# Rescheduling of the second batch's attention stage: q1 transposes, context rounding, column and row sums, and LayerNorm statistics across all engines

A Trainium2 kernel in raw Bass, reviewed for correctness before it was run.

## The reference

~~~python
import numpy as np
import jax
import jax.numpy as jnp
def _softmax(x, axis=-1):
    return jax.nn.softmax(x, axis=axis)
def _gelu(x):
    return jax.nn.gelu(x, approximate=True)
def _silu(x):
    return jax.nn.silu(x)
def _sigmoid(x):
    return jax.nn.sigmoid(x)
def _layernorm(x, axis=-1, eps=1e-05):
    m = jnp.mean(x, axis=axis, keepdims=True)
    v = jnp.var(x, axis=axis, keepdims=True)
    return (x - m) / jnp.sqrt(v + eps)
def _scatter_add(tgt, idx, src, axis=0):
    return tgt.at[idx].add(src)
def _segment_sum(src, seg, n):
    return jax.ops.segment_sum(src, seg, n)
kernel_name = 'mk_flamingo_gated_d1_seqx_r4_0bcec6'
def setup_inputs(seed: int=0):
    np.random.seed(seed)
    _w = jnp.asarray
    def _rec_inputs():
        import jax
        import jax.numpy as jnp
        _rk = jax.random.key(seed)
        x = -0.000125 + 0.9999 * jax.random.normal(jax.random.fold_in(_rk, 1), (2, 512, 1024), jnp.float32)
        _lenS = 512 - jax.random.randint(jax.random.fold_in(_rk, 7), (2,), 0, max(1, 512 // 4) + 1, jnp.int32)
        _lenS2 = 1024 - jax.random.randint(jax.random.fold_in(_rk, 8), (2,), 0, max(1, 1024 // 4) + 1, jnp.int32)
        _ctx_4096P = jax.random.normal(jax.random.fold_in(_rk, 11), (2, 16, 1024), jnp.float32)
        _ctx_4096c = jax.random.dirichlet(jax.random.fold_in(_rk, 511), 0.3 * jnp.ones((16,), jnp.float32), (2, 1024))
        _ctx_4096t = jnp.einsum('bsk,bkd->bsd', _ctx_4096c, _ctx_4096P)
        _ctx_4096t = _ctx_4096t * jax.lax.rsqrt(jnp.mean(jnp.square(_ctx_4096t)) + 1e-12) * 0.953939
        ctx_4096 = -5.72187e-05 + 0.999849 * (_ctx_4096t + 0.3 * jax.random.normal(jax.random.fold_in(_rk, 611), (2, 1024, 1024), jnp.float32))
        _g = jax.random.normal(jax.random.fold_in(_rk, 9001), (2, 1), jnp.float32)
        _g = jnp.sign(_g) * jnp.maximum(jnp.abs(_g), 1.0) + (_g == 0) * 1.0
        g_xattn = _g[0]
        g_ffn = _g[1]
        return (x, ctx_4096, g_xattn, g_ffn)
    x, ctx_4096, g_xattn, g_ffn = _rec_inputs()
    def _L0_xattn_setup():
        import jax, jax.numpy as jnp
        import numpy as np
        QMIN = 0.0
        QMAX = 255.0
        def fake_quant(x, scale, zp):
            s = scale.reshape(())
            z = zp.reshape(())
            q = jnp.clip(jnp.round(x / s + z), QMIN, QMAX)
            return (q - z) * s
        key = jax.random.key(seed)
        k1, k2 = jax.random.split(key)
        B, M, K, N = (4, 512, 1024, 1024)
        x1 = jax.random.normal(k1, (B, M, K), dtype=jnp.float32)
        x2 = jax.random.normal(k2, (B, K, N), dtype=jnp.float32)
        x1_scale = jnp.full((1,), 8.0 / 255.0, dtype=jnp.float32)
        x1_zp = jnp.full((1,), 128.0, dtype=jnp.float32)
        x2_scale = jnp.full((1,), 8.0 / 255.0, dtype=jnp.float32)
        x2_zp = jnp.full((1,), 128.0, dtype=jnp.float32)
        return {'x1': x1, 'x2': x2, 'x1_scale': x1_scale, 'x1_zp': x1_zp, 'x2_scale': x2_scale, 'x2_zp': x2_zp}
    _L0_xattn_all = _L0_xattn_setup()
    _L0_xattn_in = {k: v for k, v in _L0_xattn_all.items() if k in ('x1_scale', 'x1_zp', 'x2_scale', 'x2_zp')}
    del _L0_xattn_all
    def _L0_ffn_setup():
        import jax, jax.numpy as jnp
        import numpy as np
        B, S, D, O, E, R = (4, 512, 1024, 1024, 8, 16)
        SCALING = 32.0 / 16.0
        MAX_THRESHOLD = 0.125
        key = jax.random.key(seed)
        ks = jax.random.split(key, 8)
        return {'x': jax.random.normal(ks[0], (B, S, D), jnp.float32), 'W_base': jax.random.normal(ks[1], (O, D), jnp.float32) * (1.0 / np.sqrt(D)), 'b_base': jax.random.normal(ks[2], (O,), jnp.float32) * 0.02, 'W_gate': jax.random.normal(ks[3], (E, D), jnp.float32) * (1.0 / np.sqrt(D)), 'W_thr': jax.random.normal(ks[4], (D,), jnp.float32) * (1.0 / np.sqrt(D)), 'b_thr': jax.random.normal(ks[5], (1,), jnp.float32) * 0.02, 'A_w': jax.random.normal(ks[6], (E, R, D), jnp.float32) * (1.0 / np.sqrt(D)), 'B_w': jax.random.normal(ks[7], (E, O, R), jnp.float32) * (1.0 / np.sqrt(R))}
    _L0_ffn_all = _L0_ffn_setup()
    _L0_ffn_in = {k: v for k, v in _L0_ffn_all.items() if k in ('W_base', 'b_base', 'W_gate', 'W_thr', 'b_thr', 'A_w', 'B_w')}
    del _L0_ffn_all
    return {'x': x, 'ctx_4096': ctx_4096, 'g_xattn': g_xattn, 'g_ffn': g_ffn, 'L0_xattn_x1_scale': _L0_xattn_in['x1_scale'], 'L0_xattn_x1_zp': _L0_xattn_in['x1_zp'], 'L0_xattn_x2_scale': _L0_xattn_in['x2_scale'], 'L0_xattn_x2_zp': _L0_xattn_in['x2_zp'], 'L0_ffn_W_base': _L0_ffn_in['W_base'], 'L0_ffn_b_base': _L0_ffn_in['b_base'], 'L0_ffn_W_gate': _L0_ffn_in['W_gate'], 'L0_ffn_W_thr': _L0_ffn_in['W_thr'], 'L0_ffn_b_thr': _L0_ffn_in['b_thr'], 'L0_ffn_A_w': _L0_ffn_in['A_w'], 'L0_ffn_B_w': _L0_ffn_in['B_w']}
def reference(x, ctx_4096, g_xattn, g_ffn, L0_xattn_x1_scale, L0_xattn_x1_zp, L0_xattn_x2_scale, L0_xattn_x2_zp, L0_ffn_W_base, L0_ffn_b_base, L0_ffn_W_gate, L0_ffn_W_thr, L0_ffn_b_thr, L0_ffn_A_w, L0_ffn_B_w):
    import jax
    import jax.numpy as jnp
    def _L0_xattn_ref(x1, x2, x1_scale, x1_zp, x2_scale, x2_zp):
        import jax, jax.numpy as jnp
        import numpy as np
        QMIN = 0.0
        QMAX = 255.0
        def fake_quant(x, scale, zp):
            s = scale.reshape(())
            z = zp.reshape(())
            q = jnp.clip(jnp.round(x / s + z), QMIN, QMAX)
            return (q - z) * s
        q1 = fake_quant(x1, x1_scale, x1_zp)
        q2 = fake_quant(x2, x2_scale, x2_zp)
        return jnp.matmul(q1, q2)
    def _L0_ffn_ref(x, W_base, b_base, W_gate, W_thr, b_thr, A_w, B_w):
        import jax, jax.numpy as jnp
        import numpy as np
        B, S, D, O, E, R = (4, 512, 1024, 1024, 8, 16)
        SCALING = 32.0 / 16.0
        MAX_THRESHOLD = 0.125
        base = jnp.einsum('bsd,od->bso', x, W_base) + b_base
        xf = x.reshape(-1, D)
        gate = jax.nn.softmax(xf @ W_gate.T, axis=-1)
        thr = jax.nn.sigmoid(xf @ W_thr + b_thr[0]) * MAX_THRESHOLD
        adapted = gate - thr[:, None]
        selected = (adapted >= 0).astype(x.dtype)
        w = adapted * selected
        wsum = jnp.sum(w, axis=-1, keepdims=True)
        wsum = jnp.where(wsum == 0, jnp.ones_like(wsum), wsum)
        w = w / wsum
        h = jnp.einsum('nd,erd->ner', xf, A_w)
        moe = jnp.einsum('ner,ne,eor->no', h, w, B_w) * SCALING
        return base + moe.reshape(base.shape)
    x = x + jnp.tanh(g_xattn[0]) * _L0_xattn_ref(_layernorm(x, axis=-1), ctx_4096, L0_xattn_x1_scale, L0_xattn_x1_zp, L0_xattn_x2_scale, L0_xattn_x2_zp)
    x = x + jnp.tanh(g_ffn[0]) * _L0_ffn_ref(_layernorm(x, axis=-1), L0_ffn_W_base, L0_ffn_b_base, L0_ffn_W_gate, L0_ffn_W_thr, L0_ffn_b_thr, L0_ffn_A_w, L0_ffn_B_w)
    return x
_drawn_inputs = setup_inputs
def setup_inputs(seed=0):
    import zlib
    import numpy as np
    out = dict(_drawn_inputs(seed))
    spreads = {}
    factors = {'L0_ffn_b_base': 62.626, 'L0_ffn_W_thr': 24.161}
    for name, (base, spread) in spreads.items():
        noise = np.random.default_rng([zlib.crc32(name.encode()), seed]).standard_normal(out[name].shape)
        drawn = base * np.exp(spread * noise) if base else spread * noise
        out[name] = jnp.asarray(drawn.astype(out[name].dtype))
    for name, factor in factors.items():
        out[name] = (out[name] * factor).astype(out[name].dtype)
    return out
~~~

## The kernel before

This version passed the check below.

Parts that the change does not touch are left out, as marked.

~~~python
from contextlib import ExitStack
import concourse.bass as bass
from concourse import mybir
F32 = mybir.dt.float32
F32R = mybir.dt.float32r
BF16 = mybir.dt.bfloat16
FP16 = mybir.dt.float16
ALU = mybir.AluOpType
ACT = mybir.ActivationFunctionType
AX = mybir.AxisListType
P = 128
ROUND = 12582912.0
QMAX = 255.0
CENTRE = 128.0
EPS = 1e-5
SCALING = 2.0
MAX_THRESHOLD = 0.125
def gated_block(nc, x, ctx_in, g_x, g_f, x1_scale, x1_zp, x2_scale, x2_zp,
                W_base, b_base, W_gate, W_thr, b_thr, A_w, B_w, out):
    B, S, D = x.shape
    O = W_base.shape[0]
    E, R, _ = A_w.shape
    assert E * R == P and O == D
    KT = D // P
    MT = S // P
    T = B * MT
    H = 512
    NH = D // H
    KH = KT // NH
    CPH = KT // 2
    CPB = NH * CPH
    G = P + E + 1
    GP = G + G % 2
    WC = GP + O
    NP = 3
    step = -(-WC // (2 * NP)) * 2
    piece = [(i * step, min((i + 1) * step, WC)) for i in range(NP)]
    outp = [(max(GP - a, 0), max(a - GP, 0), b - max(a, GP)) for a, b in piece]
    NS = 6
    NW = 3
    A1_AFTER = 3
    WH = O // P // NH
    chunks = [("ctx", c) for c in range(CPB)] + [("A", 0), ("gates", 0)]
    chunks += [("W", o) for o in range(O // P)] + [("B", 0)]
    chunks += [("ctx", c) for c in range(CPB, B * CPB)]
    slot_of = {key: n % NS for n, key in enumerate(chunks)}
    turn_of = {key: n // NS + 1 for n, key in enumerate(chunks)}
    early = [("A", 0, 0), ("A", 0, 1), ("gates", 0, 0)] + [("W", o, i) for o in range(2) for i in range(NH)]
    late = [("W", o, i) for o in range(2, O // P) for i in range(NH)] + [("B", 0, 0), ("B", 0, 1)]
    flips = [("q1", t) for t in range(MT)] + [("rows", 0), ("cols", 0, 0), ("cols", 0, 1)] + early
    flips += late[:3] + [("ln", 0, 0), ("ln", 0, 1)] + late[3:6]
    for t in range(T):
        if t == A1_AFTER:
            flips += [("rows", 1), ("cols", 1, 1)]
        if t == 0:
            flips += late[6:10]
        if t + 1 < T:
            flips += [("ln", t + 1, 0), ("ln", t + 1, 1)]
        if t == 0:
            flips += late[10:12]
        if t + 2 == A1_AFTER:
            flips += [("q1", MT), ("q1", MT + 1)]
        if t + 1 == A1_AFTER:
            flips += [("cols", 1, 0)]
        flips += [("hw", t, 0)]
        if t == 0:
            flips += late[12:]
        if t + 2 == A1_AFTER:
            flips += [("q1", MT + 2), ("q1", MT + 3)]
    flip_no = {key: n for n, key in enumerate(flips)}
    flip_bank_of, before_in_bank, last_in_bank = {}, {}, {}
    n_alternate = 0
    for n, key in enumerate(flips):
        if key in early:
            i = (5, 0, 7)[early.index(key) % 3]
        elif key in late:
            i = (0, 7, 5, 3, 4, 5, 3, 4, 5, 3, 4, 5, 3, 4)[late.index(key)]
        elif key[0] == "q1" and key[1] >= MT:
            i = 1 + key[1] % 2
        else:
            i = 6 + n_alternate % 2
            n_alternate += 2 if key[0] == "rows" else 1
        flip_bank_of[key] = i
        before_in_bank[key] = last_in_bank.get(i)
        last_in_bank[i] = key
    copies = [k for k in flips if k[0] == "q1"]
    reads = [k for k in flips if k[0] != "q1"]
    split_keys = [k for k in reads if k[0] not in ("rows", "cols")]
    copy_no = {key: n for n, key in enumerate(copies)}
    read_no = {key: n for n, key in enumerate(reads)}
    split_no = {key: n for n, key in enumerate(split_keys)}
# ... lines 92 to 95 left out
    with es:
        def sb(name, shape, dt=F32):
            return es.enter_context(nc.sbuf_tensor(name, shape, dt))
        def sem(name):
            return es.enter_context(nc.semaphore(name))
# ... lines 101 to 103 left out
        work = sb("work", [P, NW, D])
        q1 = sb("q1", [P, 2, D], BF16)
        q1T = sb("q1T", [P, KT, S], BF16)
        WTh = sb("WTh", [P, KT, WC], F32R)
# ... lines 108 to 130 left out
        bank = [es.enter_context(nc.psum_tensor(f"bank{i}", [P, H], F32)) for i in range(8)]
        S1, Z1, S2, Z2, GX, GF, BT_ = [prm[:, i:i + 1] for i in range(7)]
        (R1, R2, TGX, TGF, SS, CA, D1, D1C, RROW, BROW, NBT, Z1D, D2) = [con[:, i:i + 1] for i in range(13)]
        s_scales = sem("s_scales")
        s_param = sem("s_param")
# ... lines 136 to 154 left out
        flip_read = sem("flip_read")
        q1T_copied = sem("q1T_copied")
        prod_ready = sem("prod_ready")
        x1_part = sem("x1_part")
# ... lines 159 to 187 left out
        def _(sp):
# ... lines 189 to 225 left out
            for t in range(T):
                b, m = t // MT, t % MT
                if t < T - 1:
                    sp.wait_ge(out_part, NP * (t + 1))
                    sp.dma_start(out[b, m * P:(m + 1) * P, :], xs[:, t, :]).then_inc(s_stored, 16)
                else:
                    for i, (_, c, n) in enumerate(outp):
                        sp.wait_ge(out_part, NP * t + i + 1)
                        sp.dma_start(out[b, m * P:(m + 1) * P, c:c + n], xs[:, t, c:c + n]).then_inc(s_stored, 16)
            sp.wait_ge(s_stored, 16 * (T - 1 + NP))
        def arrived(eng, key):
            eng.wait_ge(slot_loaded[slot_of[key]], 16 * turn_of[key])
        def split_views(key):
# ... lines 239 to 242 left out
            if kind == "ln":
                j = n % 2
                cols = slice(i * H, (i + 1) * H)
                return src[:, :], lnTh[:, j, cols], lnTl[:, j, cols]
            if kind == "B":
                v = [t_[:, :].rearrange("k (p j) -> k j p", j=8)[:, 4 * i:4 * i + 4, :] for t_ in (BTh, BTl)]
# ... lines 249 to 258 left out
        def _(pool):
            n_step = [0]
            def link(ins):
                n_step[0] += 1
                ins.then_inc(pool_step, 1)
                pool.wait_ge(pool_step, n_step[0])
            link(nc.gpsimd.memset(idf[:, :], 0.0))
            link(nc.gpsimd.affine_select(out=idf[:, :], in_=idf[:, :], compare_op=ALU.not_equal, fill=1.0,
                                         base=0, pattern=[[-1, P]], channel_multiplier=1))
            nc.gpsimd.tensor_copy(idb[:, :], idf[:, :]).then_inc(s_ident, 1)
            nc.gpsimd.memset(ones_b[:, :], 1.0).then_inc(s_ident, 1)
            nc.gpsimd.memset(ones_h[:, :], 1.0).then_inc(s_ident, 1)
            link(nc.gpsimd.memset(mhalf[:, :], -0.5))
            if GP > G:
                nc.gpsimd.memset(WTh[:, :, G:GP].bitcast(F32), 0.0).then_inc(s_ident, 1)
                nc.gpsimd.memset(WTl[:, :, G:GP].bitcast(F32), 0.0).then_inc(s_ident, 1)
            def ln_coefs(i, t):
                pool.wait_ge(moments[i], t + 1)
                mean, var = mv[:, i, t, 0:1], mv[:, i, t, 1:2]
                ve, y, c, scale, bias = [cf[:, i, t, n:n + 1] for n in range(5)]
                link(nc.gpsimd.tensor_scalar(ve, var, EPS, None, ALU.add))
                link(nc.gpsimd.tensor_tensor(scale if i else y, ve, mhalf[:, :], ALU.pow))
                if i == 0:
                    link(nc.gpsimd.tensor_tensor(scale, y, R1, ALU.mult))
                    link(nc.gpsimd.tensor_tensor(c, mean, scale, ALU.mult))
                    nc.gpsimd.tensor_tensor(bias, Z1, c, ALU.subtract).then_inc(coefs[i], 1)
                else:
                    link(nc.gpsimd.tensor_tensor(c, mean, scale, ALU.mult))
                    nc.gpsimd.tensor_scalar(bias, c, -1.0, None, ALU.mult).then_inc(coefs[i], 1)
            n_add = [0]
            def sum_k(c):
                b, h, k2 = c // CPB, c % CPB // CPH, c % CPH
                pool.wait_ge(q2_ready, c + 1)
                tiles = [q2[:, 2 * k2 + i, h * H:(h + 1) * H] for i in range(2)]
                if k2 == 0:
                    if h:
                        pool.wait_ge(flipped, flip_no["cols", b, h - 1] + 1)
                    nc.gpsimd.tensor_tensor(colacc[:, :], tiles[0], tiles[1], ALU.add).then_inc(col_added, 1)
                    n_add[0] += 1
                else:
                    for tile in tiles:
                        pool.wait_ge(col_added, n_add[0])
                        nc.gpsimd.tensor_tensor(colacc[:, :], colacc[:, :], tile, ALU.add).then_inc(col_added, 1)
                        n_add[0] += 1
            def add_columns(b, h):
                pool.wait_ge(flip_read, read_no["cols", b, h] + 1)
                pool.wait_ge(q1_affine, (b + 1) * MT)
                for m in range(MT):
                    if b == h == 0:
                        pool.wait_ge(x1_part, m + 1)
                    part = xs[:, b * MT + m, h * H:(h + 1) * H]
                    nc.gpsimd.tensor_tensor(part, part, colbc[:, h * H:(h + 1) * H], ALU.add).then_inc(cols_added, 1)
            def add_bias(t):
                pool.wait_ge(row_added, t + 1)
                nc.gpsimd.tensor_tensor(xs[:, t, :], xs[:, t, :], tb[:, :], ALU.add).then_inc(xb_ready, 1)
            pool.wait_ge(s_scales, 4 * 16)
            pool.wait_ge(s_recip, 1)
            for m in range(MT):
                ln_coefs(0, m)
            add_columns(0, 0)
            add_columns(0, 1)
            for m in range(MT):
                ln_coefs(1, m)
            pool.wait_ge(s_const, 2)
            for t in range(T):
                if t == A1_AFTER:
                    add_columns(1, 1)
                    for m in range(MT, T):
                        ln_coefs(1, m)
                add_bias(t)
                if t == 0:
                    for m in range(MT, T):
                        ln_coefs(0, m)
                if t + 2 == A1_AFTER:
                    for c in range(CPB, CPB + CPH):
                        sum_k(c)
                if t + 1 == A1_AFTER:
                    for c in range(CPB + CPH, 2 * CPB):
                        sum_k(c)
                    add_columns(1, 0)
        @block.scalar
        def _(act):
            for i, p in enumerate((x1_zp, x2_zp)):
                act.dma_start(prm[:, 2 * i + 1:2 * i + 2], p.rearrange("(a d) -> a d", a=1).to_broadcast([P, 1])
                              ).then_inc(s_scales, 16)
            for i, p in enumerate((g_x, g_f, b_thr)):
                act.dma_start(prm[:, 4 + i:5 + i], p.rearrange("(a d) -> a d", a=1).to_broadcast([P, 1])
                              ).then_inc(s_param, 16)
            def work_free(key):
                n = work_no[key]
                if n >= NW:
                    kind, t = works[n - NW]
# ... lines 351 to 355 left out
            def affine_q1(t):
                w = work_free(("q", t))
                act.wait_ge(coefs[0], t + 1)
                nc.scalar.activation(w, xs[:, t, :], ACT.Identity, bias=cf[:, 0, t, 4:5],
                                     scale=cf[:, 0, t, 3:4]).then_inc(q1_affine, 1)
            def affine_ctx(c):
                arrived(act, ("ctx", c))
                s = ring[:, slot_of["ctx", c], :]
                nc.scalar.activation(s, s, ACT.Identity, bias=Z2, scale=R2).then_inc(ctx_affine, 1)
            def add_row_term(t):
                if t % MT == 0:
                    act.wait_ge(flip_read, read_no["rows", t // MT] + 1)
                act.wait_ge(ln_ready, t + 1)
                nc.scalar.activation(xs[:, t, :], xs[:, t, :], ACT.Identity, bias=rt[:, t:t + 1],
                                     scale=1.0).then_inc(row_added, 1)
            def copy_q1T(t):
                m = t % MT
                act.wait_ge(flipped, flip_no["q1", t] + 1)
                if t >= MT and m == 0:
                    act.wait_ge(prod_ready, NH * MT)
                nc.scalar.copy(q1T[:, :, m * P:(m + 1) * P],
                               bank[flip_bank_of["q1", t]][:, :].bitcast(BF16).rearrange("p (k c) -> p k c", k=KT)
                               ).then_inc(q1T_copied, 1)
            def split_hi(key):
                act.wait_ge(flipped, flip_no[key] + 1)
                if key[0] == "ln" and key[1] >= 2:
                    act.wait_ge(base_part, NP * (key[1] - 1))
                if key[0] == "hw" and key[1]:
                    act.wait_ge(base_part, NP * key[1])
                src, hi, _ = split_views(key)
                nc.scalar.copy(hi, src).then_inc(flip_hi, 1)
# ... lines 387 to 391 left out
            def gate_exps(t):
# ... lines 393 to 395 left out
                act.wait_ge(max_ready, t + 1)
                nc.scalar.activation(gt[:, j, 2:3], g[:, G - 1:G], ACT.Exp, bias=NBT, scale=-1.0).then_inc(exp_ready, 1)
                nc.scalar.activation(gt[:, j, 8:8 + E], g[:, P:P + E], ACT.Exp, bias=gt[:, j, 1:2],
                                     accum_out=gt[:, j, 4:5]).then_inc(exp_ready, 1)
# ... lines 400 to 405 left out
            affine_q1(3)
            copy_q1T(0)
            copy_q1T(1)
            act.wait_ge(s_recip, 2)
            affine_ctx(0)
            copy_q1T(2)
            affine_ctx(1)
            copy_q1T(3)
            for c in range(2, CPB):
                affine_ctx(c)
            for key in early + late[:2]:
                split_hi(key)
# ... lines 418 to 424 left out
            for t in range(T):
                if t + 1 == MT:
                    normalise(MT)
                if t == 0:
                    arrived(act, ("B", 0))
                    act.wait_ge(cols_added, NH * MT)
                    nc.scalar.copy(colbc[:, :].rearrange("p (j e r) -> p e j r", j=8, e=E),
                                   ring[:, slot_of["B", 0], :].rearrange("p (e j r) -> p e j r", e=E, j=8)
                                   ).then_inc(b_regrouped, 1)
                gate_exps(t)
                add_row_term(t)
                if t + 1 < T:
                    split_hi(("ln", t + 1, 0))
                    split_hi(("ln", t + 1, 1))
                if t == 0:
                    for key in late[10:12]:
                        split_hi(key)
                if t + 2 == A1_AFTER:
                    copy_q1T(MT)
                    copy_q1T(MT + 1)
                split_hi(("hw", t, 0))
                if t == 0:
                    for key in late[12:]:
                        split_hi(key)
                if t + 2 < T and t + 2 != MT:
                    normalise(t + 2)
                if t + 3 == A1_AFTER:
                    affine_q1(MT)
                    affine_q1(MT + 1)
                    affine_ctx(CPB)
                    affine_ctx(CPB + 1)
                if t + 2 == A1_AFTER:
                    affine_q1(MT + 2)
                    affine_q1(MT + 3)
                    for c in range(CPB + 2, CPB + 5):
                        affine_ctx(c)
                    copy_q1T(MT + 2)
                    copy_q1T(MT + 3)
                if t + 1 == A1_AFTER:
                    for c in range(CPB + 5, 2 * CPB):
                        affine_ctx(c)
        @block.vector
        def _(dve):
            n_step = [0]
            def link(ins):
                n_step[0] += 1
                ins.then_inc(dve_step, 1)
                dve.wait_ge(dve_step, n_step[0])
            def half_stats(i, t, h):
                b, m = t // MT, t % MT
                if i == 0:
                    dve.wait_ge(x_loaded[t], 16)
                else:
                    dve.wait_ge(x1_part, (b * NH + h) * MT + m + 1)
                    dve.wait_ge(cols_added, (b * NH + h) * MT + m + 1)
                nc.vector.bn_stats(st[:, i, t, h, :], xs[:, t, h * H:(h + 1) * H]).then_inc(dve_step, 1)
                n_step[0] += 1
            def ln_moments(i, t, halves=range(NH)):
                for h in halves:
                    half_stats(i, t, h)
                dve.wait_ge(dve_step, n_step[0])
                nc.vector.bn_aggr(mv[:, i, t, :], st[:, i, t, :, :].rearrange("p a b -> p (a b)")).then_inc(moments[i], 1)
            def round_q1(t):
                dve.wait_ge(q1_affine, t + 1)
                w = work[:, work_no["q", t] % NW, :]
                link(nc.vector.tensor_scalar(w, w, QMAX, 0.0, ALU.min, ALU.max))
                if t >= 2:
                    dve.wait_ge(flipped, flip_no["q1", t - 2] + 1)
                nc.vector.tensor_scalar(q1[:, t % 2, :], w, ROUND, ROUND + CENTRE,
                                        ALU.add, ALU.subtract).then_inc(q1_ready, 1)
            def round_ctx(c):
                b, h, k2 = c // CPB, c % CPB // CPH, c % CPH
                dve.wait_ge(ctx_affine, c + 1)
                s = ring[:, slot_of["ctx", c], :]
                link(nc.vector.tensor_scalar(s, s, QMAX, 0.0, ALU.min, ALU.max))
                if b:
                    dve.wait_ge(prod_ready, (h + 1) * MT)
                nc.vector.tensor_scalar(q2[:, 2 * k2:2 * k2 + 2, h * H:(h + 1) * H],
                                        s.rearrange("p (k n) -> p k n", k=2),
                                        ROUND, ROUND + CENTRE, ALU.add, ALU.subtract).then_inc(q2_ready, 1)
            def row_term(b):
                dve.wait_ge(flipped, flip_no["rows", b] + 1)
                nc.vector.tensor_scalar(rt[:, b * MT:(b + 1) * MT], bank[flip_bank_of["rows", b]][:, 0:MT], RROW, BROW,
                                        ALU.mult, ALU.add).then_inc(flip_read, 1)
            def col_term(b, h):
                dve.wait_ge(flipped, flip_no["cols", b, h] + 1)
                nc.vector.tensor_scalar(colbc[:, h * H:(h + 1) * H], bank[flip_bank_of["cols", b, h]][:, :], D1C, None,
                                        ALU.mult).then_inc(flip_read, 1)
            def add_product(b, h, m):
                n = (b * NH + h) * MT + m
                dve.wait_ge(prod_ready, n + 1)
                if n >= MT:
                    dve.wait_ge(cols_added, n + 1)
                part = xs[:, b * MT + m, h * H:(h + 1) * H]
                nc.vector.scalar_tensor_tensor(out=part, in0=bank[prod_bank(h, m)][:, :], scalar=CA, in1=part,
                                               op0=ALU.mult, op1=ALU.add).then_inc(x1_part, 1)
            def split_lo(key):
                dve.wait_ge(flip_hi, split_no[key] + 1)
                src, hi, lo = split_views(key)
                nc.vector.tensor_tensor(lo, src, hi.bitcast(F32), ALU.subtract).then_inc(flip_read, 1)
            def gate_max(t):
                j = t % 2
                dve.wait_ge(g_ready, t + 1)
                link(nc.vector.tensor_reduce(gt[:, j, 0:1], bank[3 * j][:, P:P + E], AX.X, ALU.max))
                nc.vector.tensor_scalar(gt[:, j, 1:2], gt[:, j, 0:1], -1.0, None, ALU.mult).then_inc(max_ready, 1)
            def gate_weights(t):
                j = t % 2
                g = gt[:, j, :]
                dve.wait_ge(exp_ready, 2 * (t + 1))
                link(nc.vector.tensor_scalar(g[:, 3:4], g[:, 2:3], 1.0, None, ALU.add))
                link(nc.vector.reciprocal(g[:, 5:7], g[:, 3:5]))
                link(nc.vector.tensor_scalar(g[:, 7:8], g[:, 5:6], MAX_THRESHOLD, None, ALU.mult))
                link(nc.vector.tensor_scalar(g[:, 16:16 + E], g[:, 8:8 + E], g[:, 6:7], g[:, 7:8],
                                             ALU.mult, ALU.subtract))
                link(nc.vector.tensor_scalar(g[:, 24:24 + E], g[:, 16:16 + E], 0.0, 0.0, ALU.max, ALU.add,
                                             accum_out=g[:, 32:33]))
                link(nc.vector.tensor_scalar(g[:, 33:34], g[:, 32:33], 0.0, g[:, 32:33], ALU.is_equal, ALU.add))
                link(nc.vector.reciprocal(g[:, 34:35], g[:, 33:34]))
                link(nc.vector.tensor_scalar(g[:, 40:40 + E], g[:, 24:24 + E], g[:, 34:35], SCALING,
                                             ALU.mult, ALU.mult))
                if t:
                    dve.wait_ge(flipped, flip_no["hw", t - 1, 0] + 1)
                nc.vector.tensor_tensor(hw[:, :].rearrange("p (e r) -> p e r", e=E),
                                        bank[3 * j][:, 0:P].rearrange("p (e r) -> p e r", e=E),
                                        g[:, 40:40 + E].unsqueeze(2).to_broadcast([P, E, R]),
                                        ALU.mult).then_inc(hw_ready, 1)
            def finish(t):
                j = t % 2
                dve.wait_ge(xb_ready, t + 1)
                for i, (a, c, n) in enumerate(outp):
                    dve.wait_ge(base_part, NP * t + i + 1)
                    part = xs[:, t, c:c + n]
                    nc.vector.scalar_tensor_tensor(out=part, in0=bank[3 * j + i][:, a:a + n], scalar=TGF, in1=part,
                                                   op0=ALU.mult, op1=ALU.add).then_inc(out_part, 1)
            ln_moments(0, 0)
            dve.wait_ge(s_scales, 4 * 16)
            nc.vector.reciprocal(R1, S1).then_inc(s_recip, 1)
            nc.vector.reciprocal(R2, S2).then_inc(s_recip, 1)
            for t in range(1, MT):
                ln_moments(0, t)
            for t in range(MT):
                round_q1(t)
            round_ctx(0)
            link(nc.vector.tensor_scalar(D1, Z1, -1.0, CENTRE, ALU.mult, ALU.add))
            link(nc.vector.tensor_scalar(D2, Z2, -1.0, CENTRE, ALU.mult, ALU.add))
            link(nc.vector.tensor_tensor(SS, S1, S2, ALU.mult))
            round_ctx(1)
            dve.wait_ge(s_param, 3 * 16)
            dve.wait_ge(s_tanh, 2)
            link(nc.vector.tensor_tensor(CA, SS, TGX, ALU.mult))
            link(nc.vector.tensor_tensor(D1C, CA, D1, ALU.mult))
            link(nc.vector.tensor_tensor(RROW, CA, D2, ALU.mult))
            round_ctx(2)
            link(nc.vector.tensor_tensor(Z1D, RROW, D1, ALU.mult))
            link(nc.vector.tensor_scalar(BROW, Z1D, float(D), None, ALU.mult))
            round_ctx(3)
            row_term(0)
            for c in range(4, CPB):
                round_ctx(c)
            col_term(0, 0)
            link(nc.vector.tensor_scalar(NBT, BT_, -1.0, None, ALU.mult))
            for m in range(MT):
                add_product(0, 0, m)
            col_term(0, 1)
            for n, key in enumerate(early[:5]):
                if n % 2 == 1:
                    half_stats(1, n // 2, 0)
                split_lo(key)
            add_product(0, 1, 0)
            ln_moments(1, 0, [1])
            split_lo(early[5])
            split_lo(early[6])
            add_product(0, 1, 1)
            split_lo(late[0])
            split_lo(late[1])
            add_product(0, 1, 2)
            split_lo(late[2])
            add_product(0, 1, 3)
            half_stats(1, 2, 0)
            split_lo(("ln", 0, 0))
            split_lo(("ln", 0, 1))
            for key in late[3:6]:
                split_lo(key)
            ln_moments(1, 1, [1])
            for key in late[6:10]:
                split_lo(key)
            ln_moments(1, 2, [1])
            for t in range(T):
                gate_max(t)
                gate_weights(t)
                if t + 1 < T:
                    split_lo(("ln", t + 1, 0))
                    split_lo(("ln", t + 1, 1))
                if t == 0:
                    for key in late[10:12]:
                        split_lo(key)
                if t + 1 == A1_AFTER:
                    col_term(1, 0)
                split_lo(("hw", t, 0))
                if t == 0:
                    for key in late[12:]:
                        split_lo(key)
                    ln_moments(1, 3)
                    dve.wait_ge(s_bias, 16)
                    nc.vector.tensor_scalar(tb[:, :], tb[:, :], TGF, None, ALU.mult).then_inc(s_const, 2)
                if t + 3 == A1_AFTER:
                    for m in range(MT, T):
                        ln_moments(0, m)
                    round_q1(MT)
                    round_q1(MT + 1)
                if t + 2 == A1_AFTER:
                    for c in range(CPB, CPB + 2):
                        round_ctx(c)
                    round_q1(MT + 2)
                    round_q1(MT + 3)
                    for c in range(CPB + 2, CPB + 4):
                        round_ctx(c)
                if t + 1 == A1_AFTER:
                    for c in range(CPB + 4, CPB + 8):
                        round_ctx(c)
                finish(t)
                if t + 1 == A1_AFTER:
                    row_term(1)
                    add_product(1, 0, 0)
                    add_product(1, 0, 1)
                    col_term(1, 1)
                    add_product(1, 0, 2)
                    add_product(1, 0, 3)
                    for m in range(MT):
                        half_stats(1, MT + m, 0)
                    add_product(1, 1, 0)
                    ln_moments(1, MT, [1])
                    for m in range(1, MT):
                        add_product(1, 1, m)
                    for m in range(1, MT):
                        ln_moments(1, MT + m, [1])
        @block.tensor
        def _(pe):
            mm = nc.tensor.matmul
            def flip_bank(key):
                old = before_in_bank[key]
                if old and old in copy_no:
                    pe.wait_ge(q1T_copied, copy_no[old] + 1)
                elif old:
                    pe.wait_ge(flip_read, read_no[old] + 1)
                return bank[flip_bank_of[key]]
            def flip_q1(t):
                pe.wait_ge(q1_ready, t + 1)
                pb = flip_bank(("q1", t))[:, :].bitcast(BF16)
                for k in range(KT):
                    ins = nc.tensor.transpose(pb[:, k * P:(k + 1) * P], q1[:, t % 2, k * P:(k + 1) * P], idb[:, :])
                ins.then_inc(flipped, 1)
            def row_sums(b):
                pe.wait_ge(q1T_copied, (b + 1) * MT)
                pb = flip_bank(("rows", b))
                for m in range(MT):
                    for k in range(KT):
                        ins = mm(pb[:, m:m + 1], q1T[:, k, m * P:(m + 1) * P], ones_b[:, 0:1],
                                 start=(k == 0), stop=(k == KT - 1))
                ins.then_inc(flipped, 1)
            def product(b, h, after_chunk):
                for k2 in range(CPH):
                    pe.wait_ge(q2_ready, (b * NH + h) * CPH + k2 + 1)
                    for m in ((2, 3, 0, 1) if h and k2 == 0 else range(MT)):
                        if b == h == k2 == 0:
                            pe.wait_ge(q1T_copied, m + 1)
                        if k2 == 0 and h == 1 and m < 2:
                            pe.wait_ge(x1_part, b * NH * MT + m + 1)
                        if k2 == h == 0 and b and m == 3:
                            pe.wait_ge(out_part, NP * (A1_AFTER - 1) + 1)
                        for k in (2 * k2, 2 * k2 + 1):
                            ins = mm(bank[prod_bank(h, m)][:, :], q1T[:, k, m * P:(m + 1) * P],
                                     q2[:, k, h * H:(h + 1) * H], start=(k == 0), stop=(k == KT - 1))
                        if k == KT - 1:
                            ins.then_inc(prod_ready, 1)
                    if k2 in after_chunk:
                        after_chunk[k2]()
            def column_sums(b, h):
                pb = flip_bank(("cols", b, h))
                if b == 0:
                    pe.wait_ge(q2_ready, (b * NH + h + 1) * CPH)
                    for k in range(KT):
                        ins = mm(pb[:, :], ones_b[:, :], q2[:, k, h * H:(h + 1) * H], start=(k == 0), stop=(k == KT - 1))
# ... lines 708 to 743 left out
            def flip_ln(t):
                pe.wait_ge(ln_ready, t + 1)
                s = work[:, work_no["n", t] % NW, :]
                for i in range(NH):
                    pb = flip_bank(("ln", t, i))
                    for k in range(KH):
# ... lines 750 to 785 left out
            for t in range(MT):
                flip_q1(t)
                keep_busy(6)
            def flip_early(a, b):
                pe.wait_ge(x1_part, MT)
                for key in early[a:b]:
                    flip_weight(key)
            product(0, 0, {0: lambda: row_sums(0), 2: lambda: column_sums(0, 0)})
            product(0, 1, {0: lambda: (column_sums(0, 1), flip_early(0, 1)), 1: lambda: flip_early(1, 4),
                           2: lambda: flip_early(4, 7)})
            for key in late[:3]:
                flip_weight(key)
            flip_ln(0)
            pe.wait_ge(x1_part, NH * MT)
            for key in late[3:6]:
                flip_weight(key)
            pe.wait_ge(flip_read, read_no[late[0]] + 1)
            for t in range(T):
                if t == A1_AFTER:
                    pe.wait_ge(out_part, NP * (t - 1))
                    product(1, 0, {0: lambda: row_sums(1)})
                    column_sums(1, 1)
                    pe.wait_ge(out_part, NP * t)
                    product(1, 1, {})
                    pe.wait_ge(x1_part, 2 * NH * MT - 3)
                if t >= 2:
                    pe.wait_ge(out_part, NP * (t - 1))
                if t == 1:
                    pe.wait_ge(flip_read, read_no[late[-1]] + 1)
                pe.wait_ge(flip_read, read_no["ln", t, 1] + 1)
                combined(t, 0, late[6:10] if t == 0 else ())
                if t + 1 < T:
                    flip_ln(t + 1)
                if t == 0:
                    pe.wait_ge(flip_read, read_no[late[5]] + 1)
                if t == A1_AFTER:
                    pe.wait_ge(x1_part, 2 * NH * MT - 2)
                if t + 1 == A1_AFTER:
                    pe.wait_ge(q1T_copied, 2 * MT)
                combined(t, 1, late[10:12] if t == 0 else ())
                if t + 2 == A1_AFTER:
                    pe.wait_ge(out_part, NP * t)
                    flip_q1(MT)
                    flip_q1(MT + 1)
                if t + 1 == A1_AFTER:
                    column_sums(1, 0)
                flip_hw(t)
                if t == 0:
                    pe.wait_ge(flip_read, read_no[late[11]] + 1)
                combined(t, 2, late[12:] if t == 0 else ())
                if t + 2 == A1_AFTER:
                    flip_q1(MT + 2)
                    flip_q1(MT + 3)
                moe(t)
_INS = ['x', 'ctx_4096', 'g_xattn', 'g_ffn', 'L0_xattn_x1_scale', 'L0_xattn_x1_zp', 'L0_xattn_x2_scale',
        'L0_xattn_x2_zp', 'L0_ffn_W_base', 'L0_ffn_b_base', 'L0_ffn_W_gate', 'L0_ffn_W_thr', 'L0_ffn_b_thr',
        'L0_ffn_A_w', 'L0_ffn_B_w']
def kernel(**inputs):
    import numpy as _np
    import concourse.bacc as _bacc
    from concourse import mybir as _mybir
    from concourse.bass_utils import run_bass_kernel_spmd as _run
    nc = _bacc.Bacc("TRN2", target_bir_lowering=False, num_devices=1)
    arrays, args = {}, []
    for name in _INS:
        a = _np.ascontiguousarray(inputs[name])
        arrays[f"in_{name}_dram"] = a
        args.append(nc.dram_tensor(f"in_{name}_dram", a.shape, _mybir.dt.from_np(a.dtype), kind="ExternalInput").ap())
    shape = inputs['x'].shape
    args.append(nc.dram_tensor("out_0_dram", shape, _mybir.dt.float32, kind="ExternalOutput").ap())
# ... lines 856 to 859 left out
~~~

## The change

The change spreads the preparation of batch 1 more evenly over trips 0 to 2 of the tile loop, so that no engine carries a long burst. The q1 transposes of batch 1 move behind `combined(t, 2, ...)`, two per trip, and get a PSUM bank each (1, 2, 3, 4). The product of batch 1 starts tile by tile as its q1T copies land. The column term of half 0 is added after the product rather than before it, and its sums move into the trip that runs the product.

~~~diff
--- before.py
+++ after.py
@@ -50,23 +50,21 @@
     flips = [("q1", t) for t in range(MT)] + [("rows", 0), ("cols", 0, 0), ("cols", 0, 1)] + early
     flips += late[:3] + [("ln", 0, 0), ("ln", 0, 1)] + late[3:6]
     for t in range(T):
         if t == A1_AFTER:
-            flips += [("rows", 1), ("cols", 1, 1)]
+            flips += [("rows", 1), ("cols", 1, 0), ("cols", 1, 1)]
         if t == 0:
             flips += late[6:10]
         if t + 1 < T:
             flips += [("ln", t + 1, 0), ("ln", t + 1, 1)]
         if t == 0:
             flips += late[10:12]
-        if t + 2 == A1_AFTER:
-            flips += [("q1", MT), ("q1", MT + 1)]
-        if t + 1 == A1_AFTER:
-            flips += [("cols", 1, 0)]
         flips += [("hw", t, 0)]
         if t == 0:
             flips += late[12:]
         if t + 2 == A1_AFTER:
+            flips += [("q1", MT), ("q1", MT + 1)]
+        if t + 1 == A1_AFTER:
             flips += [("q1", MT + 2), ("q1", MT + 3)]
     flip_no = {key: n for n, key in enumerate(flips)}
     flip_bank_of, before_in_bank, last_in_bank = {}, {}, {}
     n_alternate = 0
@@ -75,9 +73,9 @@
             i = (5, 0, 7)[early.index(key) % 3]
         elif key in late:
             i = (0, 7, 5, 3, 4, 5, 3, 4, 5, 3, 4, 5, 3, 4)[late.index(key)]
         elif key[0] == "q1" and key[1] >= MT:
-            i = 1 + key[1] % 2
+            i = (1, 2, 3, 4)[key[1] - MT]
         else:
             i = 6 + n_alternate % 2
             n_alternate += 2 if key[0] == "rows" else 1
         flip_bank_of[key] = i
@@ -303,10 +301,10 @@
             def add_columns(b, h):
                 pool.wait_ge(flip_read, read_no["cols", b, h] + 1)
                 pool.wait_ge(q1_affine, (b + 1) * MT)
                 for m in range(MT):
-                    if b == h == 0:
-                        pool.wait_ge(x1_part, m + 1)
+                    if h == 0:
+                        pool.wait_ge(x1_part, b * NH * MT + m + 1)
                     part = xs[:, b * MT + m, h * H:(h + 1) * H]
                     nc.gpsimd.tensor_tensor(part, part, colbc[:, h * H:(h + 1) * H], ALU.add).then_inc(cols_added, 1)
             def add_bias(t):
                 pool.wait_ge(row_added, t + 1)
@@ -316,27 +314,31 @@
             for m in range(MT):
                 ln_coefs(0, m)
             add_columns(0, 0)
             add_columns(0, 1)
-            for m in range(MT):
-                ln_coefs(1, m)
+            ln_coefs(1, 0)
+            ln_coefs(0, MT)
+            ln_coefs(1, 1)
+            ln_coefs(1, 2)
+            ln_coefs(0, MT + 1)
+            ln_coefs(1, 3)
             pool.wait_ge(s_const, 2)
             for t in range(T):
                 if t == A1_AFTER:
+                    add_columns(1, 0)
                     add_columns(1, 1)
                     for m in range(MT, T):
                         ln_coefs(1, m)
                 add_bias(t)
                 if t == 0:
-                    for m in range(MT, T):
-                        ln_coefs(0, m)
+                    ln_coefs(0, MT + 2)
+                    ln_coefs(0, MT + 3)
                 if t + 2 == A1_AFTER:
                     for c in range(CPB, CPB + CPH):
                         sum_k(c)
                 if t + 1 == A1_AFTER:
                     for c in range(CPB + CPH, 2 * CPB):
                         sum_k(c)
-                    add_columns(1, 0)
         @block.scalar
         def _(act):
             for i, p in enumerate((x1_zp, x2_zp)):
                 act.dma_start(prm[:, 2 * i + 1:2 * i + 2], p.rearrange("(a d) -> a d", a=1).to_broadcast([P, 1])
@@ -438,11 +440,8 @@
                     split_hi(("ln", t + 1, 1))
                 if t == 0:
                     for key in late[10:12]:
                         split_hi(key)
-                if t + 2 == A1_AFTER:
-                    copy_q1T(MT)
-                    copy_q1T(MT + 1)
                 split_hi(("hw", t, 0))
                 if t == 0:
                     for key in late[12:]:
                         split_hi(key)
@@ -455,15 +454,19 @@
                     affine_ctx(CPB + 1)
                 if t + 2 == A1_AFTER:
                     affine_q1(MT + 2)
                     affine_q1(MT + 3)
-                    for c in range(CPB + 2, CPB + 5):
-                        affine_ctx(c)
+                    copy_q1T(MT)
+                    copy_q1T(MT + 1)
+                    affine_ctx(CPB + 2)
+                    affine_ctx(CPB + 3)
+                if t + 1 == A1_AFTER:
+                    affine_ctx(CPB + 4)
+                    affine_ctx(CPB + 5)
                     copy_q1T(MT + 2)
                     copy_q1T(MT + 3)
-                if t + 1 == A1_AFTER:
-                    for c in range(CPB + 5, 2 * CPB):
-                        affine_ctx(c)
+                    affine_ctx(CPB + 6)
+                    affine_ctx(CPB + 7)
         @block.vector
         def _(dve):
             n_step = [0]
             def link(ins):
@@ -512,9 +515,9 @@
                                         ALU.mult).then_inc(flip_read, 1)
             def add_product(b, h, m):
                 n = (b * NH + h) * MT + m
                 dve.wait_ge(prod_ready, n + 1)
-                if n >= MT:
+                if h:
                     dve.wait_ge(cols_added, n + 1)
                 part = xs[:, b * MT + m, h * H:(h + 1) * H]
                 nc.vector.scalar_tensor_tensor(out=part, in0=bank[prod_bank(h, m)][:, :], scalar=CA, in1=part,
                                                op0=ALU.mult, op1=ALU.add).then_inc(x1_part, 1)
@@ -578,19 +581,24 @@
             link(nc.vector.tensor_tensor(Z1D, RROW, D1, ALU.mult))
             link(nc.vector.tensor_scalar(BROW, Z1D, float(D), None, ALU.mult))
             round_ctx(3)
             row_term(0)
-            for c in range(4, CPB):
+            for c in range(4, CPB - 1):
                 round_ctx(c)
+            link(nc.vector.tensor_scalar(NBT, BT_, -1.0, None, ALU.mult))
+            add_product(0, 0, 0)
+            add_product(0, 0, 1)
+            round_ctx(CPB - 1)
             col_term(0, 0)
-            link(nc.vector.tensor_scalar(NBT, BT_, -1.0, None, ALU.mult))
-            for m in range(MT):
-                add_product(0, 0, m)
+            add_product(0, 0, 2)
+            add_product(0, 0, 3)
             col_term(0, 1)
             for n, key in enumerate(early[:5]):
                 if n % 2 == 1:
                     half_stats(1, n // 2, 0)
                 split_lo(key)
+                if n == 3:
+                    ln_moments(0, MT)
             add_product(0, 1, 0)
             ln_moments(1, 0, [1])
             split_lo(early[5])
             split_lo(early[6])
@@ -618,39 +626,44 @@
                 if t == 0:
                     for key in late[10:12]:
                         split_lo(key)
                 if t + 1 == A1_AFTER:
-                    col_term(1, 0)
+                    round_ctx(CPB + 2)
                 split_lo(("hw", t, 0))
                 if t == 0:
+                    ln_moments(0, MT + 1)
                     for key in late[12:]:
                         split_lo(key)
                     ln_moments(1, 3)
                     dve.wait_ge(s_bias, 16)
                     nc.vector.tensor_scalar(tb[:, :], tb[:, :], TGF, None, ALU.mult).then_inc(s_const, 2)
-                if t + 3 == A1_AFTER:
-                    for m in range(MT, T):
-                        ln_moments(0, m)
+                if t == 0:
+                    ln_moments(0, MT + 2)
+                if t + 2 == A1_AFTER:
                     round_q1(MT)
                     round_q1(MT + 1)
+                    round_ctx(CPB)
+                    round_ctx(CPB + 1)
+                if t + 1 == A1_AFTER:
+                    round_ctx(CPB + 3)
+                    round_q1(MT + 3)
+                    round_ctx(CPB + 4)
+                    round_ctx(CPB + 5)
+                finish(t)
+                if t == 0:
+                    ln_moments(0, MT + 3)
                 if t + 2 == A1_AFTER:
-                    for c in range(CPB, CPB + 2):
-                        round_ctx(c)
                     round_q1(MT + 2)
-                    round_q1(MT + 3)
-                    for c in range(CPB + 2, CPB + 4):
-                        round_ctx(c)
                 if t + 1 == A1_AFTER:
-                    for c in range(CPB + 4, CPB + 8):
-                        round_ctx(c)
-                finish(t)
-                if t + 1 == A1_AFTER:
+                    round_ctx(CPB + 6)
+                    round_ctx(CPB + 7)
                     row_term(1)
+                    col_term(1, 0)
                     add_product(1, 0, 0)
                     add_product(1, 0, 1)
-                    col_term(1, 1)
                     add_product(1, 0, 2)
                     add_product(1, 0, 3)
+                    col_term(1, 1)
                     for m in range(MT):
                         half_stats(1, MT + m, 0)
                     add_product(1, 1, 0)
                     ln_moments(1, MT, [1])
@@ -685,10 +698,10 @@
             def product(b, h, after_chunk):
                 for k2 in range(CPH):
                     pe.wait_ge(q2_ready, (b * NH + h) * CPH + k2 + 1)
                     for m in ((2, 3, 0, 1) if h and k2 == 0 else range(MT)):
-                        if b == h == k2 == 0:
-                            pe.wait_ge(q1T_copied, m + 1)
+                        if h == k2 == 0:
+                            pe.wait_ge(q1T_copied, b * MT + m + 1)
                         if k2 == 0 and h == 1 and m < 2:
                             pe.wait_ge(x1_part, b * NH * MT + m + 1)
                         if k2 == h == 0 and b and m == 3:
                             pe.wait_ge(out_part, NP * (A1_AFTER - 1) + 1)
@@ -801,13 +814,11 @@
                 flip_weight(key)
             pe.wait_ge(flip_read, read_no[late[0]] + 1)
             for t in range(T):
                 if t == A1_AFTER:
-                    pe.wait_ge(out_part, NP * (t - 1))
-                    product(1, 0, {0: lambda: row_sums(1)})
-                    column_sums(1, 1)
+                    product(1, 0, {0: lambda: (row_sums(1), column_sums(1, 0))})
                     pe.wait_ge(out_part, NP * t)
-                    product(1, 1, {})
+                    product(1, 1, {1: lambda: column_sums(1, 1)})
                     pe.wait_ge(x1_part, 2 * NH * MT - 3)
                 if t >= 2:
                     pe.wait_ge(out_part, NP * (t - 1))
                 if t == 1:
@@ -820,23 +831,19 @@
                     pe.wait_ge(flip_read, read_no[late[5]] + 1)
                 if t == A1_AFTER:
                     pe.wait_ge(x1_part, 2 * NH * MT - 2)
                 if t + 1 == A1_AFTER:
-                    pe.wait_ge(q1T_copied, 2 * MT)
+                    pe.wait_ge(q1T_copied, MT + 2)
                 combined(t, 1, late[10:12] if t == 0 else ())
-                if t + 2 == A1_AFTER:
-                    pe.wait_ge(out_part, NP * t)
-                    flip_q1(MT)
-                    flip_q1(MT + 1)
-                if t + 1 == A1_AFTER:
-                    column_sums(1, 0)
                 flip_hw(t)
                 if t == 0:
                     pe.wait_ge(flip_read, read_no[late[11]] + 1)
                 combined(t, 2, late[12:] if t == 0 else ())
-                if t + 2 == A1_AFTER:
-                    flip_q1(MT + 2)
-                    flip_q1(MT + 3)
+                if t + 2 == A1_AFTER or t + 1 == A1_AFTER:
+                    pe.wait_ge(out_part, NP * t)
+                    first = 2 * MT - 2 * (A1_AFTER - t)
+                    flip_q1(first)
+                    flip_q1(first + 1)
                 moe(t)
 _INS = ['x', 'ctx_4096', 'g_xattn', 'g_ffn', 'L0_xattn_x1_scale', 'L0_xattn_x1_zp', 'L0_xattn_x2_scale',
         'L0_xattn_x2_zp', 'L0_ffn_W_base', 'L0_ffn_b_base', 'L0_ffn_W_gate', 'L0_ffn_W_thr', 'L0_ffn_b_thr',
         'L0_ffn_A_w', 'L0_ffn_B_w']
~~~

## The check

The check is the build for the chip, then a run in the instruction-level simulator with its race detector on. The run must end, and the outputs must be finite and agree with the reference within bounds. The ways it can end:

A. it passes
B. a data race: two accesses to the same memory (SBUF, PSUM or DRAM) that nothing orders, a PSUM bank conflict among them
C. a semaphore race: a wait that different increments can meet, or an increment or clear that is not ordered with a wait and can change what the wait sees
D. deadlock or hang: instructions wait on each other for ever, whether the build finds the cycle, the simulator stops, or the run times out
E. NaN or inf turns up in an output or on the way
F. wrong values: finite, but they differ from the reference by more than the check allows
G. a read of memory that was never written or still holds another tile's data, or an access out of bounds
H. the build refuses the kernel: no space, an operand or instruction that the hardware rules do not allow, or a check of the builder such as low-precision accumulation
I. the chip stops the program with an error

## The review, before the run

**Constants.** MT=4, T=8, NH=2, CPH=4, CPB=8, NP=3, A1_AFTER=3.

**PSUM map.** `prod_bank` is not shown, but the code that passed fixes it.
- Tile t keeps its gates and base in banks `3 * j + i`.
- The old trip 3 waited only for `out_part` 6 before products m=0..2, which frees banks 3, 4 and 5. For m=3 it waited for 7, which frees bank 0.
- Early flips use banks 5 and 0 during `product(0, 1)`, and h=1 reuses the banks of m=0 and m=1. Half 0 therefore uses 3, 4, 5, 0 and half 1 uses 3, 4, 1, 2.
- The waits for `x1_part` 13 and 14 before `combined(3, 0)` and `combined(3, 1)` agree with this.

**Least trusted place: banks 3 and 4 between `flip_q1(6)`/`flip_q1(7)` and `product(1, 0)`.**
- `i = (1, 2, 3, 4)[key[1] - MT]` puts q1(6) in bank 3 and q1(7) in bank 4. PE writes them at t=2, after `combined(2, 2)`.
- ACT reads them in `copy_q1T(MT + 2)` and `copy_q1T(MT + 3)`, after `affine_ctx(12)` and `affine_ctx(13)`.
- PE's next steps are `moe(2)`, then `product(1, 0)`, whose m=0 matmul writes bank 3 with `start`.
- Its guards are `q2_ready` 9, reached at t=1, and `pe.wait_ge(q1T_copied, b * MT + m + 1)`, which is 5 for m=0 and 6 for m=1.
- Both counts are already covered by `pe.wait_ge(q1T_copied, MT + 2)` before `combined(2, 1)`. The copy out of bank 3 is count 7 and the copy out of bank 4 is count 8.
- The wait proves that the operand q1T tile is ready, not that the output bank is empty. The `flip_bank` history covers only flip against flip.
- `moe(2)` plausibly waits for the hw split. ACT does its half of that split before these copies, so it orders nothing here. `out_part` 6 concerns `finish(1)` only.
- The old code used banks 1 and 2 and waited for `2 * MT` copies before `combined(2, 1)`, so this hazard is new.
- PE's write and ACT's read of one bank are unordered. The PSUM page of the Trainium skill says hardware does not arbitrate such a pair. Waiting for 8 copies before m=0 would close it.

**Checked and safe.**
- Banks 1 and 2 for q1(4) and q1(5): `out_part` 3 frees them, and six copies are awaited before `combined(2, 1)`.
- Writing flips into banks 3 and 4: `out_part` 6 covers `finish(1)`. That also covers m=2 in bank 5, so dropping the old wait does no harm there.
- Flip numbering: PE issues hw(1), q1(4), q1(5), then hw(2), q1(6), q1(7), then rows(1), cols(1,0), cols(1,1), as listed. DVE's `flip_read` order matches.
- Banks 6/7: rows(1) and cols(1,0) share bank 7, and cols(1,0) waits for `row_term(1)`. DVE reaches that after `finish(2)`, which needs only work issued earlier.
- `colacc`: `sum_k(12)` waits for the cols(1,0) flip. `add_bias(2)` precedes it on Pool, so `finish(2)` is not blocked and there is no cycle.
- `xs` half 0 of batch 1: Pool waits for `x1_part` 9 to 12, and statistics wait for `cols_added` 9 to 12.
- `xs` half 1: `add_product` waits for `cols_added` 13 to 16, and `add_columns(1, 1)` comes after `add_columns(1, 0)`.
- `moments[0]` rises in tile order. Pool's interleaved `ln_coefs` calls wait only on earlier DVE work, and `ln_moments(0, 7)` follows `finish(0)`, whose `add_bias(0)` comes before `ln_coefs(0, 6)`.
- `add_product(0, 0, 0)` before `round_ctx(7)`: it needs only chunks 0 to 3.
- `q1` buffers: `round_q1(6)` waits for flip q1(4), and `round_q1(7)` for flip q1(5).
- `q2_ready` and `ctx_affine` still rise in chunk order.
- Numerics: only the order of the column and product additions changes. Shapes and dtypes are unchanged.

**Chances.** A 8%, B 84%, C 2%, D 3%, E 0.5%, F 1.5%, G 0.5%, H 0.3%, I 0.2%.

Forecast: B

## The result

The version failed with a data race.

~~~text
PsumBankConflict: PSUM bank conflict (core 0): Activation READ(bank3) and the earlier PE WRITE(bank3) both use PSUM bank 3, partitions 0-31, and nothing orders them: the earlier instruction is PE instruction #606 and engine Activation is only synchronized with PE instructions through #587. Two engines may not access one 2048-byte PSUM bank within the same 32-partition quadrant at the same time, reads included and whether or not their bytes overlap (here partitions 0-127 on PE and 0-127 on Activation): the bank is one single-ported RAM per partition and the hardware does not arbitrate. On trn2 the NEFF runs to completion and NRT reports TRAINIUM_NC_ERROR_TYPE_PSUM_COLLISION (NRT_EXEC_COMPLETED_WITH_ERR, code 1004), a colliding read can return corrupted data and a colliding Activation or DVE write is mostly dropped; measured for every pairing of a PE write, an Activation read or write and a DVE read or write in one block, clean across quadrants and across banks. Order the two with a semaphore wait, or put them on different banks. (neuron-cc's scheduler fences such pairs, in a pass concourse does not run; Tile serializes the accesses to each PSUM bank.)
Prior Instruction I-1984 :  PE Matmult out=[dt.float32@bank3_set:[[512, 128], [1, 512]]] in=[dt.bfloat16@q2_set+1024:[[8192, 128], [1, 512]], dt.bfloat16@q1T_set+512:[[4096, 128], [1, 128]]] start_tensor_calc=False stop_tensor_calc=False tile_size=(128, 128) tile_position=(0, 0) 
Current Instruction I-556 : ACT TensorCopy wait:S[flipped]>=42 out=[dt.bfloat16@q1T_set+256:[[4096, 128], [512, 8], [1, 128]]] in=[dt.bfloat16@bank3_set:[[1024, 128], [1, 1024]]]  update:S[q1T_copied]++1
~~~

## The repair

A later version passed the same check. Against the failing version:

~~~diff
--- before.py
+++ after.py
@@ -68,19 +68,19 @@
     flip_no = {key: n for n, key in enumerate(flips)}
     flip_bank_of, before_in_bank, last_in_bank = {}, {}, {}
     n_alternate = 0
     for n, key in enumerate(flips):
         if key in early:
             i = (5, 0, 7)[early.index(key) % 3]
         elif key in late:
             i = (0, 7, 5, 3, 4, 5, 3, 4, 5, 3, 4, 5, 3, 4)[late.index(key)]
         elif key[0] == "q1" and key[1] >= MT:
-            i = (1, 2, 3, 4)[key[1] - MT]
+            i = (1, 2, 5, 4)[key[1] - MT]
         else:
             i = 6 + n_alternate % 2
             n_alternate += 2 if key[0] == "rows" else 1
         flip_bank_of[key] = i
         before_in_bank[key] = last_in_bank.get(i)
         last_in_bank[i] = key
     copies = [k for k in flips if k[0] == "q1"]
     reads = [k for k in flips if k[0] != "q1"]
     split_keys = [k for k in reads if k[0] not in ("rows", "cols")]
@@ -694,19 +694,19 @@
                     for k in range(KT):
                         ins = mm(pb[:, m:m + 1], q1T[:, k, m * P:(m + 1) * P], ones_b[:, 0:1],
                                  start=(k == 0), stop=(k == KT - 1))
                 ins.then_inc(flipped, 1)
             def product(b, h, after_chunk):
                 for k2 in range(CPH):
                     pe.wait_ge(q2_ready, (b * NH + h) * CPH + k2 + 1)
                     for m in ((2, 3, 0, 1) if h and k2 == 0 else range(MT)):
                         if h == k2 == 0:
-                            pe.wait_ge(q1T_copied, b * MT + m + 1)
+                            pe.wait_ge(q1T_copied, b * MT + (m + 1 if b == 0 or m == 0 else MT))
                         if k2 == 0 and h == 1 and m < 2:
                             pe.wait_ge(x1_part, b * NH * MT + m + 1)
                         if k2 == h == 0 and b and m == 3:
                             pe.wait_ge(out_part, NP * (A1_AFTER - 1) + 1)
                         for k in (2 * k2, 2 * k2 + 1):
                             ins = mm(bank[prod_bank(h, m)][:, :], q1T[:, k, m * P:(m + 1) * P],
                                      q2[:, k, h * H:(h + 1) * H], start=(k == 0), stop=(k == KT - 1))
                         if k == KT - 1:
                             ins.then_inc(prod_ready, 1)
~~~

## Which parts matter

Each of these was run through the same check:

- only the part of the repair at lines 77 to 77 (from `i = (1, 2, 3, 4)[key[1] - MT]`) of the failing version: failed with a data race, as before
- only the part of the repair at lines 703 to 703 (from `pe.wait_ge(q1T_copied, b * MT + m + 1)`) of the failing version: failed with a data race, as before

## Why

The fault lies between two edits that do not meet.

`i = (1, 2, 3, 4)[key[1] - MT]` gives the transposes q1(6) and q1(7) banks 3 and 4. PE now issues them after `combined(2, 2)`. `copy_q1T(MT + 2)` and `copy_q1T(MT + 3)` on ACT read those banks and raise `q1T_copied` to 7 and 8.

PE then goes through `moe(2)` into `product(1, 0, ...)`. With k2 = 0 each m waits for `pe.wait_ge(q1T_copied, b * MT + m + 1)`. That is 5 for m=0 and 6 for m=1. Both counts were met before `combined(2, 1)`, by `pe.wait_ge(q1T_copied, MT + 2)`. They say that the q1T tile to be read is ready. They do not say that the output bank has been emptied. The stronger wait in `row_sums(1)`, `(b + 1) * MT` = 8, stands in `after_chunk[0]`, behind the matmuls of the first chunk.

The message fits number by number.
- The list `flips` puts q1(6) at place 42, counted from one, so ACT's `wait:S[flipped]>=42` belongs to `copy_q1T(MT + 2)`. Its output offset `q1T_set+256` is m=2.
- The matmul reads `q1T_set+512` (k=1, m=0) and `q2_set+1024` (k=1, h=0), and writes bank 3. It is a matmul of half 0, m=0, and after q1(6) only `product(1, 0, ...)` issues one.
- The tool calls the PE write the earlier one. In the simulated order PE had already written bank 3 when ACT came to copy q1(6) from it.

The version before put batch 1's q1 tiles in banks 1 and 2. PE also waited for `2 * MT` copies before `combined(2, 1)`, so all four tiles had been copied well before this product.

The repair has two parts, and the runs show that neither is enough alone.
- `i = (1, 2, 5, 4)[key[1] - MT]` takes q1(6) out of bank 3. So m=0 may start at count 5 without meeting a pending copy. Bank 3's last reader is then `finish(1)`, covered by the wait `out_part` 6 before the q1 flips of trip 2.
- `b * MT + (m + 1 if b == 0 or m == 0 else MT)` makes m=1, 2 and 3 of batch 1 wait for 8. The writes of banks 4 and 5 then come after both copies.

With the wait alone, m=0 still waits for 5 and bank 3 still holds q1(6), so the reported pair remains. With the bank alone, m=1 still waits for 6 while q1(7), count 8, sits in bank 4. There m=2 waits for 7, which happens to be the copy out of bank 5. The failing version thus held two hazards, on banks 3 and 4, and the report named the first one met.

The pair cures the fault. `q1T_copied` is incremented by the copy itself, so PE's writes of banks 4 and 5 follow the completed reads. The other parts of the change, such as LayerNorm statistics, column sums, `add_columns` and the order of `round_ctx`, were left alone by the repair, so the cure did not need them changed.

Not settled: `prod_bank` is not printed. The message confirms bank 3 for half 0, m=0. Banks 4 and 5 for m=1 and m=2 are inferred, and they fit both partial runs. Those runs' messages are not printed, so the bank each one hit is inferred too.

## On a chip

Yes, it could do harm. The Trainium skill's PSUM page says that a PE write and a ScalarE read of one bank and quadrant at once raise a collision error, with status 1004 and mostly wrong data in the colliding read. By the code, if the matmul merely lands first, without overlap, ACT copies partial products into q1T instead of the transposed q1, and that tile's rows of batch 1 come out wrong.

## The review in hindsight

The review was right, in place and in letter. It asked of the new wait two separate things: whether the operand is ready and whether the output bank is empty. The deciding step was "The wait proves that the operand q1T tile is ready, not that the output bank is empty", with the counts beside it: 5 and 6 awaited, 7 and 8 needed. It derived banks 3, 4, 5, 0 for half 0 from the older waits, and the message later confirmed bank 3. It also saw that the `flip_bank` history orders flips only against flips, and that the old code had both other banks and a wait for `2 * MT`.

It named bank 4 as a second hazard, which fits the partial run with the bank change alone. Its remedy, eight copies before m=0, is a different one from the repair and was not run. The repair lets m=0 start at count 5 by clearing bank 3 of the flip.

## What to carry to other kernels

When a wait is loosened from "all" to "just the tile needed", check what the old count also protected, above all the PSUM bank that the released instruction writes. When scratch tiles move to other banks, list every writer of each new bank, not only those that the bank's own bookkeeping follows, and compare the count of the last reader with the count the next writer waits for. Do this for each tile separately: here two banks were at risk, and either part of the repair alone still raced.
